# A change to a kernel

A Trainium2 kernel in raw Bass. Each change is traced through the code before it is run; then its result is given, and at the end why.

## The inputs

The reference program's inputs, by name, type and shape:

~~~text
x: float32 [8, 64, 256]
ctx_1024: float32 [8, 1024, 256]
mask_BxS2_bf1: bool [8, 1024]
L0_xattn_cos: float32 [1024, 32]
L0_xattn_sin: float32 [1024, 32]
L0_xattn_ln_lat_g: float32 [256]
L0_xattn_ln_lat_b: float32 [256]
L0_xattn_ln_ctx_g: float32 [256]
L0_xattn_ln_ctx_b: float32 [256]
L0_xattn_Wq: float32 [256, 1024]
L0_xattn_Wkv: float32 [256, 2048]
L0_xattn_Wo: float32 [1024, 256]
L0_xattn_bo: float32 [256]
L0_attn_Wq1: float32 [256, 256]
L0_attn_Wq2: float32 [256, 256]
L0_attn_Wk1: float32 [256, 256]
L0_attn_Wk2: float32 [256, 256]
L0_attn_Wv: float32 [512, 256]
L0_attn_Wc: float32 [256, 512]
L0_attn_gn_w: float32 [32]
L0_attn_gn_b: float32 [32]
L0_attn_gamma: float32 [32]
L0_attn_lq1: float32 [16, 1, 1]
L0_attn_lk1: float32 [16, 1, 1]
L0_attn_lq2: float32 [16, 1, 1]
L0_attn_lk2: float32 [16, 1, 1]
L0_ffn_w1_w: float32 [1024, 256]
L0_ffn_w1_s: float32 [1024]
L0_ffn_w2_w: float32 [1024, 256]
L0_ffn_w2_s: float32 [1024]
L0_ffn_h1_w: float32 [1024, 1024]
L0_ffn_h1_s: float32 [1024]
L0_ffn_h2_w: float32 [1024, 1024]
L0_ffn_h2_s: float32 [1024]
L0_ffn_w3_w: float32 [256, 1024]
L0_ffn_w3_s: float32 [256]
L1_xattn_g_x: float32 [256]
L1_xattn_b_x: float32 [256]
L1_xattn_g_l: float32 [256]
L1_xattn_b_l: float32 [256]
L1_xattn_Wq: float32 [256, 1024]
L1_xattn_Wkv: float32 [256, 2048]
L1_xattn_Wout: float32 [1024, 256]
L1_xattn_g_o: float32 [256]
L1_xattn_b_o: float32 [256]
L1_attn_Wq: float32 [256, 1024]
L1_attn_bq: float32 [1024]
L1_attn_Wkv: float32 [256, 256]
L1_attn_bkv: float32 [256]
L1_attn_Wo: float32 [1024, 256]
L1_ffn_gate_w: float32 [32, 256]
L1_ffn_gate_bias: float32 [32]
L1_ffn_expert_gate: float32 [32, 128, 256]
L1_ffn_expert_up: float32 [32, 128, 256]
L1_ffn_expert_down: float32 [32, 256, 128]
L1_ffn_shared_gate: float32 [256, 256]
L1_ffn_shared_up: float32 [256, 256]
L1_ffn_shared_down: float32 [256, 256]
~~~

## The kernel

This version passes the check below. Parts that the changes do not touch are left out, as marked.

~~~python
from contextlib import ExitStack
import numpy as np
import concourse.bass as bass
from concourse import mybir
F32 = mybir.dt.float32
F32R = mybir.dt.float32r
U8 = mybir.dt.uint8
ALU = mybir.AluOpType
ACT = mybir.ActivationFunctionType
AX = mybir.AxisListType
P = 128
B, N, S, D = 8, 64, 1024, 256
T = B * N
TT = T // P
KD = D // P
KT = S // P
H, DH = 16, 64
PAIRS = H * DH // P
STEPS = 2 * PAIRS
ITERS = B // 2
EPS = 1e-5
MASKED = -1e30
# ... lines 23 to 27 left out
class Chain:
    def __init__(self, engine, sem):
        self.engine, self.sem, self.base, self.n = engine, sem, 0, 0
# ... lines 31 to 40 left out
class Scope:
    def __init__(self, nc, name):
        self.nc, self.name, self.stack, self.sems = nc, name, ExitStack(), []
        self.opened = ExitStack()
# ... lines 45 to 60 left out
    def sb(self, name, shape, dt=F32):
        return self.stack.enter_context(self.nc.sbuf_tensor(f"{self.name}_{name}", shape, dt))
    def ps(self, name, shape, dt=F32):
        return self.stack.enter_context(self.nc.psum_tensor(f"{self.name}_{name}", shape, dt))
    def sem(self, name):
        self.sems.append(self.stack.enter_context(self.nc.semaphore(f"{self.name}_{name}")))
        return self.sems[-1]
# ... lines 68 to 77 left out
        last = v.bn_stats(n.stats[:, t, :], src[:, t, 0:D])
# ... lines 79 to 94 left out
        last = v.tensor_scalar(dst[:, t, 0:D], src[:, t, 0:D], n.mean[:, t:t + 1], n.rstd[:, t:t + 1],
                               ALU.subtract, ALU.mult)
# ... lines 97 to 99 left out
def phase_setup(nc, g, i):
    with Scope(nc, "setup") as sc:
        loaded, zeroed, done = sc.sem("loaded"), sc.sem("zeroed"), sc.sem("done")
# ... lines 103 to 115 left out
def phase_queries(nc, g, i, layer, wq, gain, shift):
    rope = layer == 0
    with Scope(nc, f"q{layer}") as sc:
# ... lines 119 to 122 left out
        zT = sc.sb("zT", [P, KD, T])
        qT, qrT = sc.sb("qT", [P, PAIRS, T]), sc.sb("qrT", [P, PAIRS, T])
        n = norm_tensors(sc, "n", TT)
        tps = sc.ps("tps", [P, KD, T])
        qps = sc.ps("qps", [P, 2, T])
        w_loaded, g_loaded = sc.sem("w_loaded"), sc.sem("g_loaded")
        chain_sem, stored = sc.sem("chain"), sc.sem("stored")
# ... lines 130 to 165 left out
        def _(a):
            norm_root(a, n, 1)
            norm_root(a, n, 2)
            for k in range(KD):
                a.wait_ge(turned, k + 1)
                a.activation(zT[:, k, :], tps[:, k, :], ACT.Copy).then_inc(turned_copied, 1)
# ... lines 172 to 181 left out
        def _(pe):
# ... lines 183 to 190 left out
            for p in range(PAIRS):
                if p >= 2:
                    pe.wait_ge(taken, p - 1)
                    if rope:
                        pe.wait_ge(taken_rot, p - 1)
                for k in range(KD):
# ... lines 197 to 214 stand in the diff
def need(engine, sem, value):
    if not isinstance(value, int) or value > 0:
        engine.wait_ge(sem, value)
def three(pe, out, left, right, start, stop):
    (lh, ll), (rh, rl) = left, right
    pe.matmul(out, lh, rh, start=start, stop=False)
    pe.matmul(out, lh, rl, start=False, stop=False)
    return pe.matmul(out, ll, rh, start=False, stop=stop)
class Context:
# ... lines 224 to 230 stand in the diff
        self.hiT, self.loT = ([sc.sb(f"ctxT_{k}{u}", [P, KD, tiles * P], F32R) for u in range(2)] for k in ("hi", "lo"))
        self.tps = sc.ps("tps", [P, KD, 2 * P])
        if layer == 0:
            self.n = norm_tensors(sc, "n", KT)
        self.loaded, self.tables = sc.sem("ctx_loaded"), sc.sem("tables_loaded")
        self.empty, self.applied, self.affine = sc.sem("empty"), sc.sem("applied"), sc.sem("affine")
        self.turned, self.turned_hi, self.turned_lo = sc.sem("turned"), sc.sem("turned_hi"), sc.sem("turned_lo")
        self.gained = sc.sem("gained")
        self.rows_hi, self.rows_lo = sc.sem("rows_hi"), sc.sem("rows_lo")
# ... lines 240 to 248 stand in the diff
        for u in range(2):
            pool.memset(self.hi[u][:, :, D:D + 2].bitcast(F32), 1.0)
            last = pool.memset(self.lo[u][:, :, D:D + 2].bitcast(F32), 0.0)
# ... lines 252 to 258 stand in the diff
        norm_stats(v, chain, self.n, self.raw, KT)
    def apply(self, v, chain, nth):
        g = self.g
        if self.layer == 0:
            n = self.n
            v.wait_ge(n.std_ready, nth + 1)
            chain(v.reciprocal(n.rstd[:, :], n.std[:, :]))
            v.tensor_copy(g.ctx_mean[:, nth, :], n.mean[:, :])
            v.tensor_copy(g.ctx_rstd[:, nth, :], n.rstd[:, :])
            mean, rstd = n.mean[:, :], n.rstd[:, :]
        else:
# ... lines 270 to 280 stand in the diff
        pool.tensor_tensor(tiles, tiles, self.shift[:, None, :].to_broadcast(wide), ALU.add).then_inc(self.affine, 1)
    def leading_rows(self, a, nth, u):
        a.wait_ge(self.affine, (KT // 2) * (nth + 1))
        a.activation(self.hi[u][:, :, 0:D], self.raw[:, :, :], ACT.Copy).then_inc(self.rows_hi, 1)
    def rest_rows(self, pool, nth, u):
# ... lines 286 to 302 stand in the diff
        a.activation(self.hiT[u][:, :, cols], of, ACT.Copy).then_inc(self.turned_hi, 1)
    def rest_turned(self, v, nth, u, r):
        cols, of = self.turned_cols(r)
        v.wait_ge(self.turned_hi, self.rounds * nth + r + 1)
# ... lines 307 to 326 stand in the diff
        a.activation(pr[:, :, :], pr[:, :, :], ACT.Exp).then_inc(self.exped, 1)
        need(a, self.summed, e - 1)
        a.wait_ge(self.exped, e + 1)
        a.activation(self.ph[j % 2][:, :, :], pr[:, :, :], ACT.Copy).then_inc(self.led, 1)
    def rest(self, engine, pr, it, j):
        engine.wait_ge(self.led, it * STEPS + j + 1)
        engine.tensor_tensor(self.pl[j % 2][:, :, :], pr[:, :, :], self.ph[j % 2][:, :, :].bitcast(F32),
                             ALU.subtract).then_inc(self.rested, 1)
    def sums(self, pe, it, j):
        e, u, ctx = it * STEPS + j, j // PAIRS % 2, self.ctx
        pe.wait_ge(self.rested, e + 1)
        need(pe, self.normed, e)
        if j % PAIRS == 0:
            pe.wait_ge(ctx.rows_lo, it * 2 + j // PAIRS + 1)
        for kt in range(ctx.tiles):
            last = three(pe, self.ups[:, 0:D + 2], (self.ph[j % 2][:, kt, :], self.pl[j % 2][:, kt, :]),
                         (ctx.hi[u][:, kt, :], ctx.lo[u][:, kt, :]), kt == 0, kt == ctx.tiles - 1)
        last.then_inc(self.summed, 1)
    def invert(self, v, it, j):
        e = it * STEPS + j
        v.wait_ge(self.summed, e + 1)
        need(v, self.normed, e - 1)
        v.reciprocal(self.inv[:, j % 2:j % 2 + 1], self.ups[:, D:D + 1]).then_inc(self.inverted, 1)
    def normalise(self, a, it, j):
        e = it * STEPS + j
# ... lines 352 to 384 stand in the diff
        of = of.rearrange("p h (b n) -> p h b n", n=N)
        for half in range(2):
            part = slice(DH * half, DH * half + DH)
            sp.dma_start(to[part, :, half * N:half * N + N], of[part, :, nth, :]).then_inc(loaded, 16)
# ... lines 389 to 396 left out
def phase_cross0(nc, g, i):
    CLIP, LAST = 11.0, 3
    with Scope(nc, "c0") as sc:
        wk_hi, wk_lo = (sc.sb(f"wk_{k}", [P, KD, H * DH], F32R) for k in ("hi", "lo"))
        wv = sc.sb("wv", [P, KD, H * DH])
        cos, sin = sc.sb("cos", [P, S]), sc.sb("sin", [P, S])
        qd = [sc.sb(f"qd{u}", [P, PAIRS, P]) for u in range(2)]
        qrd = [sc.sb(f"qrd{u}", [P, PAIRS, P]) for u in range(2)]
# ... lines 405 to 416 stand in the diff
        block = sc.block()
        @block.sync
        def _(sp):
            def blocks(nth, u):
                load_blocks(sp, ((qd[u], g.q), (qrd[u], g.qr)), blocks_loaded[u], s.scored, nth)
# ... lines 422 to 424 left out
            sp.dma_start(wk, rows(i.l0_wk)).then_inc(s.wk_loaded, 16)
# ... lines 426 to 429 left out
            sp.dma_start(wv[:, :, :], rows(i.l0_wv)).then_inc(s.wv_loaded, 16)
# ... lines 431 to 449 left out
        def _(v):
# ... lines 451 to 456 left out
            def clip(it, j):
                v.wait_ge(s.scored, it * STEPS + j + 1)
                need(v, w.rested, it * STEPS + j)
                v.tensor_scalar(pr[:, :, :], sps[:, :, :], CLIP, -CLIP, ALU.min, ALU.max).then_inc(s.clipped, 1)
            def step(it, j):
                nth, u, p = it * 2 + j // PAIRS + 1, (j // PAIRS + 1) % 2, j % PAIRS
                more = there(it, j + PAIRS)
# ... lines 464 to 475 left out
                if there(it, j - 1):
                    w.invert(v, it, j - 1)
            v.wait_ge(ctx.tables, 32)
            ctx.statistics(v, chain, 0)
            ctx.apply(v, chain, 0)
            v.wait_ge(s.wk_hi, 1)
            v.tensor_tensor(wk_lo[:, :, :], wk, wk_hi[:, :, :].bitcast(F32), ALU.subtract).then_inc(s.wk_lo, 1)
            for r in range(ctx.rounds):
# ... lines 484 to 490 stand in the diff
                nth, u, p = it * 2 + j // PAIRS + 1, (j // PAIRS + 1) % 2, j % PAIRS
                more = there(it, j + PAIRS)
# ... lines 493 to 501 stand in the diff
                    ctx.leading_turned(a, nth, u, p - 2)
                if there(it, j):
                    w.exp(a, pr, s.clipped, it, j)
                if there(it, j - 1):
                    w.normalise(a, it, j - 1)
            norm_root(a, ctx.n, 1)
            a.wait_ge(s.wk_loaded, 16)
            a.activation(wk_hi[:, :, :], wk, ACT.Copy).then_inc(s.wk_hi, 1)
# ... lines 510 to 516 stand in the diff
                e, u, p = it * STEPS + j, j // PAIRS % 2, j % PAIRS
                if p == 0:
                    pe.wait_ge(ctx.turned_lo, (it * 2 + j // PAIRS + 1) * ctx.rounds)
                need(pe, s.roped, e)
                cols = slice(p * P, (p + 1) * P)
                for half in range(2):
                    part = slice(half * 512, half * 512 + 512)
# ... lines 524 to 527 left out
            def scores(it, j):
                e, u, p = it * STEPS + j, j // PAIRS % 2, j % PAIRS
                if p == 0:
                    pe.wait_ge(blocks_loaded[u], (it + j // STEPS + 1) * 64)
                pe.wait_ge(s.roped, e + 1)
                need(pe, s.clipped, e)
                for kt in range(KT):
                    cols = slice(kt * P, kt * P + P)
                    pe.matmul(sps[:, kt, :], kc[j % 2][:, cols], qd[u][:, p, :], start=True, stop=False)
                    last = pe.matmul(sps[:, kt, :], ks[j % 2][:, cols], qrd[u][:, p, :], start=False, stop=True)
                last.then_inc(s.scored, 1)
            def step(it, j):
                nth, p = it * 2 + j // PAIRS + 1, j % PAIRS
                if there(it, j + 1):
                    keys(it, j + 1)
# ... lines 543 to 551 stand in the diff
                    w.sums(pe, it, j - 1)
            for r in range(ctx.rounds):
                ctx.turn(pe, 0, r)
# ... lines 555 to 561 stand in the diff
        ops = sc.ps("ops", [P, TT, 512])
        loaded, biased, out_done = sc.sem("loaded"), sc.sem("biased"), sc.sem("out_done")
        block = sc.block()
        @block.sync
        def _(sp):
            sp.dma_start(wo[:, :, :], rows(i.l0_wo)).then_inc(loaded, 16)
            sp.dma_start(bo[:, :], i.l0_bo).then_inc(loaded, 16)
        @block.vector
        def _(v):
            v.wait_ge(loaded, 32)
            v.tensor_tensor(g.x_tok[:, :, :], g.x_tok[:, :, :], bo[:, None, :].to_broadcast([P, TT, D]),
                            ALU.add).then_inc(biased, 1)
# ... lines 574 to 578 left out
        def _(pe):
            pe.wait_ge(loaded, 32)
# ... lines 581 to 588 left out
    m.tps = [sc.ps(f"{name}_tps{k}", [P, T]) for k in range(KD)]
    m.normed, m.turned, m.copied = (sc.sem(f"{name}_{k}") for k in ("normed", "turned", "copied"))
# ... lines 591 to 605 left out
def phase_attn0(nc, g, i):
    HS, HH = 16, 8
# ... lines 608 to 610 left out
    with Scope(nc, "a0") as sc:
        wqk = sc.sb("wqk", [P, 4, KD, D])
        wv, wc = sc.sb("wv", [P, KD, 2 * D]), sc.sb("wc", [P, C4, D])
# ... lines 614 to 627 left out
        sps = [sc.ps(f"sps{u}", [P, 2, HH, N]) for u in range(2)]
# ... lines 629 to 661 left out
        def _(v):
# ... lines 663 to 671 left out
            for b in range(B):
                v.wait_ge(s.projected, 8 + b + 1)
                src = pps[b % 2].rearrange("p (h c e) -> p h c e", c=2, e=32)
                for c in range(2):
                    part = slice(N * c, N * c + N)
# ... lines 677 to 710 left out
            wide = [P, C4 * B, N]
# ... lines 712 to 818 left out
def phase_ffn0(nc, g, i):
    F = 1024
    M = F // P
    with Scope(nc, "f0") as sc:
# ... lines 823 to 876 left out
        def _(pe):
# ... lines 878 to 889 left out
            for layer, (w, src, loaded, ready) in enumerate(((h1, ha, s.h1_loaded, s.hidden), (h2, hb, s.h2_loaded, s.gelued))):
                pe.wait_ge(loaded, 16)
# ... lines 892 to 902 left out
            for t in range(TT):
# ... lines 904 to 908 left out
                    last = pe.matmul(up[t % 2][:, 0:D], ha[:, k, t * P:(t + 1) * P], w3[:, k, :],
                                     start=(k == 0), stop=(k == M - 1))
# ... lines 911 to 941 stand in the diff
            sp.dma_start(ctx.shift[:, :], i.l1_ctx_b).then_inc(ctx.tables, 16)
            sp.dma_start(mask8[:, :, :], i.mask).then_inc(ctx.tables, 16)
            sp.wait_ge(s.zeroed, 1)
            blocks(0, 0)
            sp.dma_start(wk[:, :, :], rows(i.l1_wkT)).then_inc(s.w_loaded, 16)
            sp.dma_start(wv[:, :, :], rows(i.l1_wv)).then_inc(s.w_loaded, 16)
            load_batches(sp, ctx, blocks)
        @block.gpsimd
        def _(pool):
            ctx.constants(pool)
# ... lines 952 to 1112 stand in the diff
        res, resn = sc.sb("res", [P, TT, D]), sc.sb("resn", [P, TT, D])
        n = norm_tensors(sc, "n", TT)
        ops = sc.ps("ops", [P, TT, 512])
        loaded, chain_sem, out_done = sc.sem("loaded"), sc.sem("chain"), sc.sem("out_done")
        block = sc.block()
        @block.sync
        def _(sp):
            sp.dma_start(wo[:, :, :], rows(i.l1_wo)).then_inc(loaded, 16)
            sp.dma_start(og[:, :], i.l1_out_g).then_inc(loaded, 16)
            sp.dma_start(ob[:, :], i.l1_out_b).then_inc(loaded, 16)
        @block.vector
        def _(v):
# ... lines 1125 to 1131 left out
            wide = [P, TT, D]
            v.wait_ge(loaded, 48)
# ... lines 1134 to 1147 left out
def phase_attn1(nc, g, i):
    HN, HD = 8, P
    UNITS = TT
    HP = HN // 2
    with Scope(nc, "a1") as sc:
# ... lines 1153 to 1164 left out
        sps = [sc.ps(f"sps{u}", [P, 2, HP, N]) for u in range(2)]
# ... lines 1166 to 1178 left out
        def _(v):
# ... lines 1180 to 1204 left out
            def normalise(unit):
                v.wait_ge(s.exped, unit + 1)
                of = sm[unit % 2]
                chain(v.tensor_reduce(su[:, :, :], of[:, :, :, :], AX.X, ALU.add))
                chain(v.reciprocal(rs[:, :, :], su[:, :, :]))
                v.tensor_tensor(of[:, :, :, :], of[:, :, :, :], rs[:, :, :, None].to_broadcast([P, 2, HP, N]),
                                ALU.mult).then_inc(s.probs, 1)
# ... lines 1212 to 1220 left out
        def _(a):
            turned_norm_scalar(a, m)
            def exp(unit):
                a.wait_ge(s.shifted, unit + 1)
                a.activation(sm[unit % 2][:, :, :, :], sm[unit % 2][:, :, :, :], ACT.Exp).then_inc(s.exped, 1)
# ... lines 1226 to 1239 left out
        def _(pe):
# ... lines 1241 to 1260 left out
            def scores(unit):
                if unit >= 2:
                    pe.wait_ge(s.shifted, unit - 1)
                for b in range(2):
                    for h in range(HP):
                        q = qT[:, 2 * unit + b, 2 * h:2 * h + 2, :].rearrange("p h n -> p (h n)")
                        last = pe.matmul(sps[unit % 2][:, b, h, :], q, kT[:, 2 * unit + b, :], start=True, stop=True)
                last.then_inc(s.scored, 1)
# ... lines 1269 to 1296 left out
def phase_experts(nc, g, i):
    E, GROUPS, PER, TOP_GROUPS = EXPERTS, 4, EXPERTS // 4, 2
    ALL = E + 2
    RING = 4
    with Scope(nc, "e1") as sc:
# ... lines 1302 to 1304 left out
        score, choice, masked, left = (sc.sb(k, [P, TT, E]) for k in ("score", "choice", "masked", "left"))
        best = sc.sb("best", [P, TT, GROUPS, 8])
        gsum, rank, gmask = (sc.sb(k, [P, TT, GROUPS]) for k in ("gsum", "rank", "gmask"))
        more, same = sc.sb("more", [P, TT, GROUPS, GROUPS]), sc.sb("same", [P, TT, GROUPS, GROUPS])
# ... lines 1309 to 1317 left out
        loaded = [sc.sem(f"loaded{u}") for u in range(RING)]
# ... lines 1319 to 1337 left out
        def _(v):
# ... lines 1339 to 1349 left out
            wide = [P, TT, GROUPS, GROUPS]
# ... lines 1351 to 1381 left out
            def add(e, u):
# ... lines 1383 to 1459 left out
def build(nc, i, o, only=range(6)):
    with Scope(nc, "g") as sc:
# ... lines 1462 to 1466 left out
        g.lat = nc.dram_tensor("lat", (B, N, D), F32, kind="Internal").ap()
# ... lines 1468 to 1470 left out
                g.zT = sx.sb("zT", [P, PAIRS, T])
# ... lines 1472 to 1480 left out
                g.zT = sx.sb("zT", [P, PAIRS, T])
# ... lines 1482 to 1488 left out
def laid_out(a):
    wide = lambda v: np.ascontiguousarray(np.broadcast_to(v, (P, v.shape[-1])))
# ... lines 1491 to 1551 left out
~~~

## The check

Each version is built for the chip and then run in the instruction-level simulator with its race detector on. The run must end, and the outputs must be finite and agree with the reference within bounds. A version can fail by a data race, a semaphore race, a deadlock, NaN or inf, wrong values, a read of memory that it has not written, or a refusal by the build. The simulator fills memory that was never written with NaN and refuses most reads of bytes that still belong to an earlier tile. The race detector takes semaphore waits and drains, with what follows from them, as order. Queue order serves between TensorE's matmuls and transposes, except in the row-tile case below; on another engine it does not order a compute instruction's write after an earlier compute instruction's read, whatever the distance. It also counts as data races, when nothing orders them, two engines on one PSUM bank and 32-partition quadrant, reads included; two matmuls from different row tiles of one tiling mode into one bank and quadrant; and two Pool instructions in which different Q7 cores both read or both write the same 16 partitions, the cores being counted from each operand's start partition. A wait on an engine's compute instruction covers its earlier compute instructions. Most reads of SBUF or PSUM bytes last written under another tensor's name are refused, padding included.

## Change 1, to the kernel above

~~~diff
--- before.py
+++ after.py
@@ -197,18 +197,18 @@
                     last = pe.matmul(qps[:, p % 2, :], w[:, k, p * P:(p + 1) * P], zT[:, k, :],
                                      start=(k == 0), stop=(k == KD - 1))
                 last.then_inc(projected, 1)
-def pipelined(engine, step, lead, chain=None, per_iteration=0):
+def pipelined(engine, step, lead, steps, chain=None, per_iteration=0):
     for j in range(lead):
         step(0, j)
     before = chain.n if chain else 0
     with engine.Fori(0, ITERS - 1) as it:
         if chain:
             chain.enter(it, per_iteration)
-        for j in range(lead, lead + STEPS):
+        for j in range(lead, lead + steps):
             step(it, j)
         if chain:
             chain.leave(before, per_iteration, ITERS - 1)
-    for j in range(lead, lead + STEPS):
+    for j in range(lead, lead + steps):
         step(ITERS - 1, j)
 def there(it, j):
     return not isinstance(it, int) or 0 <= STEPS * it + j < B * PAIRS
@@ -224,7 +224,8 @@
     def __init__(self, g, i, layer, sc):
         self.g, self.i, self.layer = g, i, layer
         self.tiles = tiles = KT + layer
-        self.rounds = -(-tiles // 2)
+        self.first = layer
+        self.rounds = KT // 2 + layer
         self.raw = sc.sb("raw", [P, tiles, D])
         self.gain, self.shift = sc.sb("gain", [P, D]), sc.sb("shift", [P, D])
         self.hi, self.lo = ([sc.sb(f"ctx_{k}{u}", [P, tiles, D + 2], F32R) for u in range(2)] for k in ("hi", "lo"))
@@ -240,9 +241,9 @@
     def load(self, sp, nth):
         need(sp, self.turned, self.rounds * nth)
         need(sp, self.rows_lo, nth)
-        sp.dma_start(self.raw[:, 0:KT, :], self.i.ctx[nth].rearrange("(p k) d -> p k d", k=KT)).then_inc(self.loaded, 16)
+        sp.dma_start(self.raw[:, self.first:, :], self.i.ctx[nth].rearrange("(p k) d -> p k d", k=KT)).then_inc(self.loaded, 16)
         if self.layer:
-            sp.dma_start(self.raw[0:N, KT, :], self.g.lat[nth]).then_inc(self.loaded, 16)
+            sp.dma_start(self.raw[0:N, 0, :], self.g.lat[nth]).then_inc(self.loaded, 16)
     def wait_loaded(self, engine, nth):
         engine.wait_ge(self.loaded, 16 * (1 + self.layer) * (nth + 1))
     def constants(self, pool):
@@ -252,7 +253,7 @@
         last.then_inc(self.empty, 1)
         pool.wait_ge(self.empty, 1)
         if self.layer:
-            pool.memset(self.raw[N:P, KT, :], 0.0).then_inc(self.empty, 1)
+            pool.memset(self.raw[N:P, 0, :], 0.0).then_inc(self.empty, 1)
             pool.wait_ge(self.empty, 2)
     def statistics(self, v, chain, nth):
         self.wait_loaded(v, nth)
@@ -270,11 +271,12 @@
             self.wait_loaded(v, nth)
             mean, rstd = g.ctx_mean[:, nth, :], g.ctx_rstd[:, nth, :]
         for t in range(KT):
-            last = v.tensor_scalar(self.raw[:, t, :], self.raw[:, t, :], mean[:, t:t + 1], rstd[:, t:t + 1],
+            tile = self.raw[:, self.first + t, :]
+            last = v.tensor_scalar(tile, tile, mean[:, t:t + 1], rstd[:, t:t + 1],
                                    ALU.subtract, ALU.mult)
         last.then_inc(self.applied, 1)
     def shifts(self, pool, nth, r):
-        wide, tiles = [P, 2, D], self.raw[:, 2 * r:2 * r + 2, :]
+        wide, tiles = [P, 2, D], self.raw[:, self.first + 2 * r:self.first + 2 * r + 2, :]
         pool.wait_ge(self.applied, nth + 1)
         pool.tensor_tensor(tiles, tiles, self.gain[:, None, :].to_broadcast(wide), ALU.mult).then_inc(self.gained, 1)
         pool.wait_ge(self.gained, (KT // 2) * nth + r + 1)
@@ -286,17 +288,23 @@
         pool.wait_ge(self.rows_hi, nth + 1)
         pool.tensor_tensor(self.lo[u][:, :, 0:D], self.raw[:, :, :], self.hi[u][:, :, 0:D].bitcast(F32),
                            ALU.subtract).then_inc(self.rows_lo, 1)
+    def turned_tiles(self, r):
+        start = self.first + 2 * (r - self.first)
+        return range(max(start, 0), start + 2)
     def turn(self, pe, nth, r):
-        pe.wait_ge(self.affine, (KT // 2) * nth + min(r + 1, KT // 2))
+        if r < self.first:
+            pe.wait_ge(self.applied, nth + 1)
+        else:
+            pe.wait_ge(self.affine, (KT // 2) * nth + r - self.first + 1)
         need(pe, self.turned_lo, self.rounds * nth + r)
         for k in range(KD):
-            for c in range(min(2, self.tiles - 2 * r)):
-                last = pe.transpose(self.tps[:, k, c * P:c * P + P], self.raw[:, 2 * r + c, k * P:(k + 1) * P],
+            for c, t in enumerate(self.turned_tiles(r)):
+                last = pe.transpose(self.tps[:, k, c * P:c * P + P], self.raw[:, t, k * P:(k + 1) * P],
                                     self.g.ident[:, :])
         last.then_inc(self.turned, 1)
     def turned_cols(self, r):
-        width = P * min(2, self.tiles - 2 * r)
-        return slice(2 * r * P, 2 * r * P + width), self.tps[:, :, 0:width]
+        tiles = self.turned_tiles(r)
+        return slice(tiles[0] * P, (tiles[-1] + 1) * P), self.tps[:, :, 0:len(tiles) * P]
     def leading_turned(self, a, nth, u, r):
         cols, of = self.turned_cols(r)
         a.wait_ge(self.turned, self.rounds * nth + r + 1)
@@ -307,20 +315,18 @@
         v.tensor_tensor(self.loT[u][:, :, cols], of, self.hiT[u][:, :, cols].bitcast(F32),
                         ALU.subtract).then_inc(self.turned_lo, 1)
 class Weighted:
-    def __init__(self, g, sc, ctx, wv, zT, zps):
-        self.g, self.ctx, self.wv, self.zT, self.zps = g, ctx, wv, zT, zps
+    def __init__(self, g, sc, ctx, wv, uT, uTps, zps):
+        self.g, self.ctx, self.wv, self.uT, self.uTps, self.zps = g, ctx, wv, uT, uTps, zps
+        self.zT = g.zT
         tiles = ctx.tiles
         self.ph, self.pl = ([sc.sb(f"p{k}{u}", [P, tiles, P], F32R) for u in range(2)] for k in "hl")
         self.inv = sc.sb("inv", [P, 2])
         self.un = [sc.sb(f"un{u}", [P, D]) for u in range(2)]
-        self.uT = [sc.sb(f"uT{u}", [P, KD, P]) for u in range(2)]
         self.ups = sc.ps("ups", [P, 512])
-        self.uTps = sc.ps("uTb", [P, 512])[:, 0:KD * P].rearrange("p (k q) -> p k q", k=KD)
-        for_sem = lambda k: sc.sem(k)
-        self.exped, self.led, self.rested = for_sem("exped"), for_sem("led"), for_sem("rested")
-        self.summed, self.inverted, self.normed = for_sem("summed"), for_sem("inverted"), for_sem("normed")
-        self.sumsT, self.sumsT_copied = for_sem("sumsT"), for_sem("sumsT_copied")
-        self.valued, self.valued_copied = for_sem("valued"), for_sem("valued_copied")
+        self.exped, self.led, self.rested = sc.sem("exped"), sc.sem("led"), sc.sem("rested")
+        self.summed, self.inverted, self.normed = sc.sem("summed"), sc.sem("inverted"), sc.sem("normed")
+        self.sumsT, self.sumsT_copied = sc.sem("sumsT"), sc.sem("sumsT_copied")
+        self.valued, self.valued_copied = sc.sem("valued"), sc.sem("valued_copied")
     def exp(self, a, pr, ready, it, j):
         e = it * STEPS + j
         a.wait_ge(ready, e + 1)
@@ -352,33 +358,37 @@
         a.wait_ge(self.inverted, e + 1)
         need(a, self.sumsT, e - 1)
         a.activation(self.un[j % 2][:, :], self.ups[:, 0:D], ACT.Copy, scale=self.inv[:, j % 2:j % 2 + 1]).then_inc(self.normed, 1)
-    def turn_sums(self, pe, it, j):
-        e = it * STEPS + j
-        pe.wait_ge(self.normed, e + 1)
+    def turn_sums(self, pe, it, first, count):
+        e = it * STEPS + first
+        pe.wait_ge(self.normed, e + count)
         need(pe, self.sumsT_copied, e)
-        for k in range(KD):
-            last = pe.transpose(self.uTps[:, k, :], self.un[j % 2][:, k * P:(k + 1) * P], self.g.ident[:, :])
-        last.then_inc(self.sumsT, 1)
-    def copy_sumsT(self, a, it, j):
-        e = it * STEPS + j
-        a.wait_ge(self.sumsT, e + 1)
-        need(a, self.valued, e - 1)
-        a.activation(self.uT[j % 2][:, :, :], self.uTps, ACT.Copy).then_inc(self.sumsT_copied, 1)
-    def values(self, pe, it, j):
-        e, p = it * STEPS + j, j % PAIRS
-        pe.wait_ge(self.sumsT_copied, e + 1)
+        for c in range(count):
+            for k in range(KD):
+                last = pe.transpose(self.uTps[:, c, k, :], self.un[(first + c) % 2][:, k * P:(k + 1) * P], self.g.ident[:, :])
+        last.then_inc(self.sumsT, count)
+    def copy_sumsT(self, a, it, first, count):
+        e = it * STEPS + first
+        a.wait_ge(self.sumsT, e + count)
+        need(a, self.valued, e - count * (len(self.uT) - 1))
+        a.activation(self.uT[first // count % len(self.uT)][:, :, :, :], self.uTps, ACT.Copy).then_inc(self.sumsT_copied, count)
+    def values(self, pe, it, first, count):
+        e = it * STEPS + first
+        pe.wait_ge(self.sumsT_copied, e + count)
         need(pe, self.valued_copied, e)
-        for k in range(KD):
-            last = pe.matmul(self.zps, self.wv[:, k, p * P:(p + 1) * P], self.uT[j % 2][:, k, :],
-                             start=(k == 0), stop=(k == KD - 1))
-        last.then_inc(self.valued, 1)
-    def copy_values(self, a, it, j):
-        zTb = self.zT[:, :, :].rearrange("p h (b n) -> p h b n", n=N)
-        a.wait_ge(self.valued, it * STEPS + j + 1)
+        for c in range(count):
+            p = (first + c) % PAIRS
+            for k in range(KD):
+                last = pe.matmul(self.zps[:, c, :], self.wv[:, k, p * P:(p + 1) * P],
+                                 self.uT[first // count % len(self.uT)][:, c, k, :], start=(k == 0), stop=(k == KD - 1))
+        last.then_inc(self.valued, count)
+    def copy_values(self, a, it, first, count):
+        zTb, p = self.zT[:, :, :].rearrange("p h (b n) -> p h b n", n=N), first % PAIRS
+        a.wait_ge(self.valued, it * STEPS + first + count)
         for half in range(2):
             part = slice(DH * half, DH * half + DH)
-            last = a.activation(zTb[part, j % PAIRS, it * 2 + j // PAIRS, :], self.zps[part, half * N:half * N + N], ACT.Copy)
-        last.then_inc(self.valued_copied, 1)
+            last = a.activation(zTb[part, p:p + count, it * 2 + first // PAIRS, :],
+                                self.zps[part, :, half * N:half * N + N], ACT.Copy)
+        last.then_inc(self.valued_copied, count)
 def load_blocks(sp, pairs, loaded, scored, nth):
     need(sp, scored, PAIRS * (nth - 1))
     for to, of in pairs:
@@ -405,12 +415,14 @@
         kc = [sc.sb(f"kc{u}", [P, S]) for u in range(2)]
         ks = [sc.sb(f"ks{u}", [P, S]) for u in range(2)]
         pr = sc.sb("pr", [P, KT, P])
-        zT, wk = g.zT, g.zT[:, 0:4, :].rearrange("p (k a) t -> p k (a t)", k=KD)
+        wk = g.zT[:, 0:4, :].rearrange("p (k a) t -> p k (a t)", k=KD)
         ctx = Context(g, i, 0, sc)
         kps = sc.ps("kps", [P, S])
         sps = sc.ps("sps", [P, KT, P])
-        zb = sc.ps("zb", [P, 512])
-        w = Weighted(g, sc, ctx, wv, zT, zb[:, 0:P])
+        uTb, zb = sc.ps("uTb", [P, 512]), sc.ps("zb", [P, 512])
+        uT = [sc.sb(f"uT{u}", [P, 1, KD, P]) for u in range(2)]
+        w = Weighted(g, sc, ctx, wv, uT, uTb[:, 0:KD * P].rearrange("p (c k q) -> p c k q", c=1, k=KD),
+                     zb[:, 0:P].rearrange("p (c q) -> p c q", c=1))
         s = Names(**{name: sc.sem(name) for name in (
             "wk_loaded wk_hi wk_lo wv_loaded rope_loaded chain zeroed keys roped scored clipped").split()})
         blocks_loaded = [sc.sem(f"blocks_loaded{u}") for u in range(2)]
@@ -484,7 +496,7 @@
                 ctx.rest_turned(v, 0, 0, r)
             v.wait_ge(s.rope_loaded, 32)
             rope(0, 0)
-            pipelined(v, step, LAST, chain, 2 * 4)
+            pipelined(v, step, LAST, STEPS, chain, 2 * 4)
         @block.scalar
         def _(a):
             def step(it, j):
@@ -493,9 +505,9 @@
                 if p == 0 and more:
                     norm_root(a, ctx.n, nth + 1)
                 if there(it, j - 3):
-                    w.copy_values(a, it, j - 3)
+                    w.copy_values(a, it, j - 3, 1)
                 if there(it, j - 2):
-                    w.copy_sumsT(a, it, j - 2)
+                    w.copy_sumsT(a, it, j - 2, 1)
                 if p == 4 and more:
                     ctx.leading_rows(a, nth, u)
                 if 2 <= p <= 5 and more:
@@ -510,7 +522,7 @@
             for r in range(ctx.rounds):
                 ctx.leading_turned(a, 0, 0, r)
             ctx.leading_rows(a, 0, 0)
-            pipelined(a, step, LAST)
+            pipelined(a, step, LAST, STEPS)
         @block.tensor
         def _(pe):
             def keys(it, j):
@@ -543,9 +555,9 @@
                 if there(it, j):
                     scores(it, j)
                 if there(it, j - 3):
-                    w.values(pe, it, j - 3)
+                    w.values(pe, it, j - 3, 1)
                 if there(it, j - 2):
-                    w.turn_sums(pe, it, j - 2)
+                    w.turn_sums(pe, it, j - 2, 1)
                 if 2 <= p <= 5 and there(it, j + PAIRS):
                     ctx.turn(pe, nth, p - 2)
                 if there(it, j - 1):
@@ -555,7 +567,7 @@
             pe.wait_ge(s.wk_lo, 1)
             pe.wait_ge(s.wv_loaded, 16)
             keys(0, 0)
-            pipelined(pe, step, LAST)
+            pipelined(pe, step, LAST, STEPS)
 def phase_out0(nc, g, i):
     with Scope(nc, "o0") as sc:
         wo, bo = sc.sb("wo", [P, PAIRS, D]), sc.sb("bo", [P, D])
@@ -911,31 +923,39 @@
                 last.then_inc(s.out_done, 1)
 def phase_cross1(nc, g, i):
     K9 = KT + 1
-    LAST = 4
+    QQ = 2 * P
+    CHUNKS = (K9 + 1) // 2
+    BANKS = 3
+    PER_BATCH = PAIRS // 2
+    PER_ITER = 2 * PER_BATCH
+    LAST = 2
     with Scope(nc, "c1") as sc:
         wk, wv = sc.sb("wk", [P, PAIRS, D]), sc.sb("wv", [P, KD, H * DH])
         mask8, maskb = sc.sb("mask8", [P, B, KT], U8), sc.sb("maskb", [P, B, K9])
         qd = [sc.sb(f"qd{u}", [P, PAIRS, P]) for u in range(2)]
-        qh, ql = ([sc.sb(f"q{k}{u}", [P, KD, P], F32R) for u in range(2)] for k in "hl")
-        pr = [sc.sb(f"pr{u}", [P, K9, P]) for u in range(2)]
-        top = [sc.sb(f"top{u}", [P, P]) for u in range(2)]
-        peak = sc.sb("peak", [P, 1])
-        peaks = [sc.sb(f"peaks{u}", [P, P]) for u in range(2)]
+        qh, ql = ([sc.sb(f"q{k}{u}", [P, KD, QQ], F32R) for u in range(2)] for k in "hl")
+        pr = [sc.sb(f"pr{u}", [P, K9, QQ]) for u in range(2)]
+        top, peak, peaks = sc.sb("top", [P, QQ]), sc.sb("peak", [P, 2]), sc.sb("peaks", [P, 2, P])
         ctx = Context(g, i, 1, sc)
-        sps = sc.ps("sps", [P, 12, P])
-        qb, mb = (sc.ps(k, [P, 512]) for k in ("qb", "mb"))
-        qaps = qb[:, 0:KD * P].rearrange("p (k q) -> p k q", k=KD)
-        topT, peakb = mb[:, 0:P], mb[:, P:2 * P]
-        w = Weighted(g, sc, ctx, wv, g.zT, qb[:, KD * P:KD * P + P])
+        sps = sc.ps("sps", [P, BANKS, 2, QQ])
+        qb, mb, uTb = (sc.ps(k, [P, 512]) for k in ("qb", "mb", "uTb"))
+        qaps = qb[:, :].rearrange("p (k q) -> p k q", k=KD)
+        topT, peakb = mb[:, 0:QQ].rearrange("p (c q) -> p c q", c=2), mb[:, QQ:2 * QQ].rearrange("p (c q) -> p c q", c=2)
+        w = Weighted(g, sc, ctx, wv, [sc.sb("uT", [P, 2, KD, P])],
+                     uTb[:, :].rearrange("p (c k q) -> p c k q", c=2, k=KD), topT)
         s = Names(**{name: sc.sem(name) for name in (
             "w_loaded chain zeroed absorbed absorbed_hi absorbed_lo scored masked topped topT peaked "
             "spread shifted").split()})
         blocks_loaded = [sc.sem(f"blocks_loaded{u}") for u in range(2)]
         block = sc.block()
+        def when(j):
+            return j // PER_BATCH + 1, (j // PER_BATCH + 1) % 2, j % PER_BATCH
+        def part(j, c):
+            return pr[j % 2][:, :, c * P:(c + 1) * P]
         @block.sync
         def _(sp):
             def blocks(nth, u):
-                load_blocks(sp, ((qd[u], g.q),), blocks_loaded[u], s.scored, nth)
+                load_blocks(sp, ((qd[u], g.q),), blocks_loaded[u], s.absorbed, nth)
             sp.wait_ge(ctx.empty, 2)
             ctx.load(sp, 0)
             sp.dma_start(ctx.gain[:, :], i.l1_ctx_g).then_inc(ctx.tables, 16)
@@ -952,161 +972,198 @@
             pool.memset(qd[0][:, :, :], 0.0)
             pool.memset(qd[1][:, :, :], 0.0).then_inc(s.zeroed, 1)
             def step(it, j):
-                nth, u, p = it * 2 + j // PAIRS + 1, (j // PAIRS + 1) % 2, j % PAIRS
-                more = there(it, j + PAIRS)
-                if p < KT // 2 and more:
-                    ctx.shifts(pool, nth, p)
-                if there(it, j - 1):
-                    w.rest(pool, pr[(j - 1) % 2], it, j - 1)
-                if p == 5 and more:
-                    ctx.rest_rows(pool, nth, u)
+                nth, u, q = when(j)
+                more = there(it, 2 * j + PAIRS)
+                for c in range(2):
+                    if there(it, 2 * j - 2):
+                        w.rest(pool, part(j - 1, c), it, 2 * j - 2 + c)
+                    if 1 <= q <= 2 and more:
+                        ctx.shifts(pool, it * 2 + nth, 2 * (q - 1) + c)
+                if q == 3 and more:
+                    ctx.rest_rows(pool, it * 2 + nth, u)
             pool.wait_ge(ctx.tables, 48)
             for r in range(KT // 2):
                 ctx.shifts(pool, 0, r)
             ctx.rest_rows(pool, 0, 0)
-            pipelined(pool, step, LAST)
+            pipelined(pool, step, LAST, PER_ITER)
         @block.vector
         def _(v):
             chain = Chain(v, s.chain)
             def rest_absorbed(it, j):
-                v.wait_ge(s.absorbed_hi, it * STEPS + j + 1)
+                v.wait_ge(s.absorbed_hi, it * PER_ITER + j + 1)
                 v.tensor_tensor(ql[j % 2][:, :, :], qaps, qh[j % 2][:, :, :].bitcast(F32),
                                 ALU.subtract).then_inc(s.absorbed_lo, 1)
             def masked(it, j):
-                e = it * STEPS + j
-                v.wait_ge(s.scored, e + 1)
-                need(v, w.rested, e - 1)
-                v.tensor_tensor(pr[j % 2][:, :, :], sps[:, 0:K9, :],
-                                maskb[:, it * 2 + j // PAIRS, :, None].to_broadcast([P, K9, P]),
-                                ALU.add).then_inc(s.masked, 1)
+                e = it * PER_ITER + j
+                need(v, w.rested, (e - 1) * 2)
+                for c in range(CHUNKS):
+                    tiles = slice(2 * c, min(2 * c + 2, K9))
+                    count = tiles.stop - tiles.start
+                    v.wait_ge(s.scored, e * CHUNKS + c + 1)
+                    v.tensor_tensor(pr[j % 2][:, tiles, :], sps[:, c % BANKS, 0:count, :],
+                                    maskb[:, it * 2 + j // PER_BATCH, tiles, None].to_broadcast([P, count, QQ]),
+                                    ALU.add).then_inc(s.masked, 1)
             def top_of(it, j):
-                e = it * STEPS + j
-                v.wait_ge(s.masked, e + 1)
-                need(v, s.topT, e - 1)
-                v.tensor_reduce(top[j % 2][:, :], pr[j % 2][:, :, :].rearrange("p k q -> p q k"), AX.X,
+                e = it * PER_ITER + j
+                v.wait_ge(s.masked, (e + 1) * CHUNKS)
+                need(v, s.topT, e)
+                v.tensor_reduce(top[:, :], pr[j % 2][:, :, :].rearrange("p k q -> p q k"), AX.X,
                                 ALU.max).then_inc(s.topped, 1)
             def peak_of(it, j):
-                e = it * STEPS + j
+                e = it * PER_ITER + j
                 v.wait_ge(s.topT, e + 1)
                 chain(v.tensor_reduce(peak[:, :], topT, AX.X, ALU.max))
-                need(v, s.spread, e - 1)
-                v.tensor_scalar(peaks[j % 2][:, :], g.ident[:, :], peak[:, 0:1], None, ALU.mult).then_inc(s.peaked, 1)
+                need(v, s.spread, e)
+                v.tensor_tensor(peaks[:, :, :], g.ident[:, None, :].to_broadcast([P, 2, P]),
+                                peak[:, :, None].to_broadcast([P, 2, P]), ALU.mult).then_inc(s.peaked, 1)
             def shift_by_peak(it, j):
-                v.wait_ge(s.spread, it * STEPS + j + 1)
-                v.tensor_tensor(pr[j % 2][:, :, :], pr[j % 2][:, :, :], peakb[:, None, :].to_broadcast([P, K9, P]),
-                                ALU.subtract).then_inc(s.shifted, 1)
+                v.wait_ge(s.spread, it * PER_ITER + j + 1)
+                for c in range(2):
+                    v.tensor_tensor(part(j, c), part(j, c), peakb[:, None, c, :].to_broadcast([P, K9, P]),
+                                    ALU.subtract).then_inc(s.shifted, 1)
             def step(it, j):
-                nth, u, p = it * 2 + j // PAIRS + 1, (j // PAIRS + 1) % 2, j % PAIRS
-                more = there(it, j + PAIRS)
-                if there(it, j + 1):
+                nth, u, q = when(j)
+                more = there(it, 2 * j + PAIRS)
+                if there(it, 2 * j):
+                    masked(it, j)
+                if q == 3 and more:
+                    ctx.rest_turned(v, it * 2 + nth, u, 3)
+                if there(it, 2 * j):
+                    top_of(it, j)
+                if there(it, 2 * j - 2):
+                    w.invert(v, it, 2 * j - 2)
+                if there(it, 2 * j):
+                    peak_of(it, j)
+                if 1 <= q and more:
+                    ctx.rest_turned(v, it * 2 + nth, u, (0, 1, 4)[q - 1])
+                if there(it, 2 * j + 2):
                     rest_absorbed(it, j + 1)
-                if 3 <= p and more:
-                    ctx.rest_turned(v, nth, u, p - 3)
-                if p == 0 and more:
-                    ctx.apply(v, chain, nth)
-                if there(it, j - 1):
-                    shift_by_peak(it, j - 1)
-                if there(it, j):
-                    masked(it, j)
-                    top_of(it, j)
-                if there(it, j - 2):
-                    w.invert(v, it, j - 2)
-                if there(it, j):
-                    peak_of(it, j)
-            v.memset(maskb[0:N, :, KT], 0.0)
-            v.memset(maskb[N:P, :, KT], MASKED)
+                if there(it, 2 * j - 2):
+                    w.invert(v, it, 2 * j - 1)
+                if there(it, 2 * j):
+                    shift_by_peak(it, j)
+                if q == 2 and more:
+                    ctx.rest_turned(v, it * 2 + nth, u, 2)
+                if q == 0 and more:
+                    ctx.apply(v, chain, it * 2 + nth)
+            v.memset(maskb[0:N, :, 0], 0.0)
+            v.memset(maskb[N:P, :, 0], MASKED)
             v.wait_ge(ctx.tables, 48)
-            chain(v.tensor_scalar(maskb[:, :, 0:KT], mask8[:, :, :], -1.0, -MASKED, ALU.add, ALU.mult))
+            chain(v.tensor_scalar(maskb[:, :, 1:K9], mask8[:, :, :], -1.0, -MASKED, ALU.add, ALU.mult))
             ctx.apply(v, chain, 0)
             for r in range(ctx.rounds):
                 ctx.rest_turned(v, 0, 0, r)
             rest_absorbed(0, 0)
-            pipelined(v, step, LAST, chain, STEPS)
+            pipelined(v, step, LAST, PER_ITER, chain, PER_ITER)
         @block.scalar
         def _(a):
             def lead_absorbed(it, j):
-                e = it * STEPS + j
-                a.wait_ge(s.absorbed, e + 1)
-                need(a, s.scored, e - 1)
+                e = it * PER_ITER + j
+                a.wait_ge(s.absorbed, 2 * (e + 1))
+                need(a, s.scored, (e - 1) * CHUNKS)
                 a.activation(qh[j % 2][:, :, :], qaps, ACT.Copy).then_inc(s.absorbed_hi, 1)
             def step(it, j):
-                nth, u, p = it * 2 + j // PAIRS + 1, (j // PAIRS + 1) % 2, j % PAIRS
-                more = there(it, j + PAIRS)
-                if there(it, j + 1):
+                nth, u, q = when(j)
+                more = there(it, 2 * j + PAIRS)
+                if there(it, 2 * j - 2):
+                    w.exp(a, part(j - 1, 0), s.shifted, it, 2 * j - 2)
+                if there(it, 2 * j - 4):
+                    w.copy_sumsT(a, it, 2 * j - 4, 2)
+                if q == 3 and more:
+                    ctx.leading_turned(a, it * 2 + nth, u, 3)
+                if there(it, 2 * j - 2):
+                    w.exp(a, part(j - 1, 1), s.shifted, it, 2 * j - 1)
+                if there(it, 2 * j - 4):
+                    w.copy_values(a, it, 2 * j - 4, 2)
+                if q == 3 and more:
+                    ctx.leading_rows(a, it * 2 + nth, u)
+                if there(it, 2 * j - 2):
+                    w.normalise(a, it, 2 * j - 2)
+                if 1 <= q and more:
+                    ctx.leading_turned(a, it * 2 + nth, u, (0, 1, 4)[q - 1])
+                if there(it, 2 * j + 2):
                     lead_absorbed(it, j + 1)
-                if 3 <= p and more:
-                    ctx.leading_turned(a, nth, u, p - 3)
-                if there(it, j - 3):
-                    w.normalise(a, it, j - 3)
-                if there(it, j - 4):
-                    w.copy_values(a, it, j - 4)
-                if there(it, j - 3):
-                    w.copy_sumsT(a, it, j - 3)
-                if there(it, j - 1):
-                    w.exp(a, pr[(j - 1) % 2], s.shifted, it, j - 1)
-                if p == 4 and more:
-                    ctx.leading_rows(a, nth, u)
+                if there(it, 2 * j - 2):
+                    w.normalise(a, it, 2 * j - 1)
+                if q == 2 and more:
+                    ctx.leading_turned(a, it * 2 + nth, u, 2)
             for r in range(ctx.rounds):
                 ctx.leading_turned(a, 0, 0, r)
             lead_absorbed(0, 0)
             ctx.leading_rows(a, 0, 0)
-            pipelined(a, step, LAST)
+            pipelined(a, step, LAST, PER_ITER)
         @block.tensor
         def _(pe):
             def absorb(it, j):
-                e, u, p = it * STEPS + j, j // PAIRS % 2, j % PAIRS
-                if p == 0:
-                    pe.wait_ge(blocks_loaded[u], (it + j // STEPS + 1) * 32)
-                need(pe, w.valued_copied, e - LAST - 1)
+                e, u = it * PER_ITER + j, j // PER_BATCH % 2
+                if j % PER_BATCH == 0:
+                    pe.wait_ge(blocks_loaded[u], (it + j // PER_ITER + 1) * 32)
                 need(pe, s.absorbed_lo, e)
-                for k in range(KD):
-                    last = pe.matmul(qaps[:, k, :], wk[:, p, k * P:(k + 1) * P], qd[u][:, p, :], start=True, stop=True)
-                last.then_inc(s.absorbed, 1)
-            def scores(it, j):
-                e, u, p = it * STEPS + j, j // PAIRS % 2, j % PAIRS
-                if p == 0:
-                    pe.wait_ge(ctx.turned_lo, (it * 2 + j // PAIRS + 1) * ctx.rounds)
-                pe.wait_ge(s.absorbed_lo, e + 1)
-                need(pe, s.masked, e)
-                for kt in range(K9):
-                    cols = slice(kt * P, (kt + 1) * P)
+                for c in range(2):
+                    p = (2 * j + c) % PAIRS
                     for k in range(KD):
-                        last = three(pe, sps[:, kt, :], (ctx.hiT[u][:, k, cols], ctx.loT[u][:, k, cols]),
-                                     (qh[j % 2][:, k, :], ql[j % 2][:, k, :]), k == 0, k == KD - 1)
-                last.then_inc(s.scored, 1)
+                        last = pe.matmul(qaps[:, k, c * P:(c + 1) * P], wk[:, p, k * P:(k + 1) * P], qd[u][:, p, :],
+                                         start=True, stop=True)
+                last.then_inc(s.absorbed, 2)
+            def scores(it, j, chunks):
+                e, u = it * PER_ITER + j, j // PER_BATCH % 2
+                if j % PER_BATCH == 0 and chunks[0] == 0:
+                    pe.wait_ge(ctx.turned_lo, (it * 2 + j // PER_BATCH + 1) * ctx.rounds)
+                if chunks[0] == 0:
+                    pe.wait_ge(s.absorbed_lo, e + 1)
+                for c in chunks:
+                    need(pe, s.masked, e * CHUNKS + (c - BANKS + 1 if c >= BANKS else (-1, 0, -2)[c]))
+                    for t in range(2 * c, min(2 * c + 2, K9)):
+                        cols = slice(t * P, (t + 1) * P)
+                        for k in range(KD):
+                            last = three(pe, sps[:, c % BANKS, t % 2, :], (ctx.hiT[u][:, k, cols], ctx.loT[u][:, k, cols]),
+                                         (qh[j % 2][:, k, :], ql[j % 2][:, k, :]), k == 0, k == KD - 1)
+                    last.then_inc(s.scored, 1)
             def turn_top(it, j):
-                e = it * STEPS + j
+                e = it * PER_ITER + j
                 pe.wait_ge(s.topped, e + 1)
-                need(pe, s.shifted, e)
-                pe.transpose(topT, top[j % 2][:, :], g.ident[:, :]).then_inc(s.topT, 1)
+                need(pe, s.shifted, 2 * e)
+                need(pe, w.valued_copied, 2 * (e - 1))
+                for c in range(2):
+                    last = pe.transpose(topT[:, c, :], top[:, c * P:(c + 1) * P], g.ident[:, :])
+                last.then_inc(s.topT, 1)
             def spread(it, j):
-                pe.wait_ge(s.peaked, it * STEPS + j + 1)
-                pe.matmul(peakb, g.ones[:, :], peaks[j % 2][:, :], start=True, stop=True).then_inc(s.spread, 1)
+                pe.wait_ge(s.peaked, it * PER_ITER + j + 1)
+                pe.matmul(peakb, g.ones[:, :], peaks[:, :, :], start=True, stop=True).then_inc(s.spread, 1)
             def step(it, j):
-                nth, p = it * 2 + j // PAIRS + 1, j % PAIRS
-                if there(it, j + 1):
+                nth, u, q = when(j)
+                more = there(it, 2 * j + PAIRS)
+                if there(it, 2 * j):
+                    scores(it, j, range(2))
+                if there(it, 2 * j - 4):
+                    w.turn_sums(pe, it, 2 * j - 4, 2)
+                if q == 3 and more:
+                    ctx.turn(pe, it * 2 + nth, 3)
+                if there(it, 2 * j):
+                    scores(it, j, range(2, CHUNKS))
+                if there(it, 2 * j - 4):
+                    if there(it, 2 * j - 2):
+                        pe.wait_ge(s.shifted, 2 * (it * PER_ITER + j))
+                    w.values(pe, it, 2 * j - 4, 2)
+                if there(it, 2 * j - 2):
+                    w.sums(pe, it, 2 * j - 2)
+                if there(it, 2 * j):
+                    turn_top(it, j)
+                if 1 <= q and more:
+                    ctx.turn(pe, it * 2 + nth, (0, 1, 4)[q - 1])
+                if there(it, 2 * j + 2):
                     absorb(it, j + 1)
-                if there(it, j):
-                    scores(it, j)
-                if there(it, j - 1):
-                    spread(it, j - 1)
-                if there(it, j - 4):
-                    if there(it, j + 1):
-                        pe.wait_ge(s.absorbed_lo, it * STEPS + j + 2)
-                    w.values(pe, it, j - 4)
-                if there(it, j - 3):
-                    w.turn_sums(pe, it, j - 3)
-                if there(it, j - 2):
-                    w.sums(pe, it, j - 2)
-                if 2 <= p <= 6 and there(it, j + PAIRS):
-                    ctx.turn(pe, nth, p - 2)
-                if there(it, j):
-                    turn_top(it, j)
+                if there(it, 2 * j - 2):
+                    w.sums(pe, it, 2 * j - 1)
+                if there(it, 2 * j):
+                    spread(it, j)
+                if q == 2 and more:
+                    ctx.turn(pe, it * 2 + nth, 2)
             for r in range(ctx.rounds):
                 ctx.turn(pe, 0, r)
             pe.wait_ge(s.w_loaded, 32)
             absorb(0, 0)
-            pipelined(pe, step, LAST)
+            pipelined(pe, step, LAST, PER_ITER)
 def phase_out1(nc, g, i):
     with Scope(nc, "o1") as sc:
         wo, og, ob = sc.sb("wo", [P, PAIRS, D]), sc.sb("og", [P, D]), sc.sb("ob", [P, D])
~~~

### Trace

1. The hunks, in order.
 - `pipelined` takes `steps`.
 - `Context`: the latent tile moves from raw tile 8 to tile 0 (`first = layer`). `load`, the `memset`, `apply`, `shifts`, `turn` and `turned_cols` follow.
 - `Weighted`: uT, uTps and zps are passed in; four methods take `first, count` and increment by `count`.
 - Cross0: the same with count 1.
 - Cross1: two head pairs per step (QQ = 256), 8 steps per iteration, lead 2; scores in 5 chunks over 3 banks; zps shares bank mb with topT and peakb; single top, peaks and uT; new orders on the Pool, VectorE, ScalarE and TensorE queues.

2. Loop bounds. Lead steps are j = 0, 1, the loop runs j = 2..9, and the tail runs it = 3, j = 2..9. `there(3, 2*j)` stops at j = 8; j = 8 runs exp and sums 14 and 15; j = 9 runs pair 14. Every stage gets all 64 units. One chain increment per step (`peak_of`) gives 8 per iteration, as `PER_ITER` states; layer 1 `apply` has none. Cross0 passes STEPS as before.

3. Context tiles. With first = 1, `turned_tiles`: r=0 gives tile 0, r=1 gives 1..2, r=4 gives 7..8. `shifts(r)` covers 1+2r and 2+2r, so turn r needs shift r-1: the wait is `4*nth + r`, correct. For r=0, tile 0 is unscaled and waits `applied`, whose engine waited for both loads. Layer 0 gives 4nth+r+1, as before. Rows 64..127 of tile 0: memset, `empty` 2, then the load, in order. maskb column 0 now carries the latent mask and 1..8 the context mask.

4. Does a turn use a tile early? The order on TensorE, ScalarE and VectorE is q1: r0; q2: r1, r2; q3: r3, r4. Shifts 0 and 1 run at q1, 2 and 3 at q2, so turn 3 at q3 finds affine 4nth+3. `apply` at the end of q0 precedes all. The next load waits turned 5nth and rows_lo nth, both reached at the preceding q3.

5. Are hi and hiT overwritten while read? hiT[u] is first rewritten at q1, after a `turned` wait on a TensorE instruction behind batch nth-2's last scores. hi[u] is rewritten at q3 by `leading_rows`, after `exp(2j-1)` waited summed 2j-2; the last sums of nth-2 ran at q0. lo follows rows_hi. Closed.

6. Scores banks: chunks 0..4 use banks 0,1,2,0,1. Chunk 0 needs chunk 3 of step e-1 read: 5(e-1)+4 = 5e-1; chunk 1 needs 5e; chunk 2 needs 5e-2; chunks 3 and 4 need 5e+1 and 5e+2. The code's `(-1, 0, -2)[c]` and `c - BANKS + 1` match. At e=0 the values are not positive and `need` skips them. Tile 8 sits alone in chunk 4, slot 0, and `masked` reads count 1.

7. Bank mb has three users, and the Trainium skill's PSUM page makes any two engines on one bank and quadrant a collision, reads included. In step j, `values(2j-4)` follows a wait on shifted 2e, so VectorE has finished both reads of step j-1. `turn_top(j)` waits valued_copied 2(e-1), exactly the pair just written (total 2(e-2)+2), so ScalarE is out. `peak_of` waits topT; `spread` waits peaked; shift waits spread. At j=8 the shifted wait is still present (unit 14 exists); at j=9 VectorE has no further access. Each value group is started and finished before the other starts, so clearing the bank's bits harms no partial sum.

8. Other single buffers. `top`: VectorE needs topT e. `peaks`: needs spread e. `peak`: its last reader raised peaked, which spread waited, and VectorE waited spread before the next reduce. uT: `need(valued, e - 2*0)` = e, all earlier pairs read. uTb (512 columns, one bank): `sumsT_copied` e. un: normalise(2j-2) needs sumsT 2j-3, met at 2j-2 by the turn of pair 2j-4.

9. pr[j%2]: `masked` needs rested 2(e-1), both halves of step j-2. Exp waits shifted 2j-1 then 2j, one increment per half; the halves are disjoint columns. ph[0] at e = 2j-2 needs summed 2j-3, which is sums(2j-4). pl follows led.

10. qb is now all qaps, 512 columns, one bank. `absorb` needs absorbed_lo e; ScalarE waits absorbed 2(e+1); VectorE waits absorbed_hi. qh reuse needs scored 5(e-1), step e-2 complete. qd reload waits absorbed 8(nth-1): eight per batch, correct.

11. Cycles at q3, j=3. TensorE: chunks 0-1, turn_sums(2), turn 3, chunks 2-4, values(2), sums(4), turn_top(3). ScalarE: exp 4, copy_sumsT, leading_turned 3, exp 5, copy_values, leading_rows. VectorE: masked, rest_turned 3, top_of, invert 4, peak_of. turn 3 needs turned_lo for r2, which ends VectorE step 2; r4 needs r3, done before top_of. exp 5 needs summed 4, from step 2. turn_top needs only top_of, shift(2) and copy_values(2), each earlier. Then sums(5) needs normalise(4), which needs invert 4, before peak_of. spread needs peaked; shift follows invert 5. No cycle. `load_batches` is left out, but its printed waits are all met by earlier steps under either order of its two loads.

12. Operands and space. Each VectorE input pair holds at most one PSUM tensor; Pool touches only SBUF. copy_values moves [64, 2, 64] both sides. PSUM: sps 3, qb, mb, uTb, ups, tps: 8 banks. SBUF grows about 13 KiB; printed cross1 tensors sum to about 161,400 bytes and g's visible ones to about 22,000, against about 208 KiB, leaving tens of KiB.

13. A matmul or activation now raises a semaphore by 2. The skill's overview lists compute increments as 1. Every counter has one incrementing engine and every wait value is consistent with jumps of 2, so only a build refusal could follow; the printed code shows no such refusal.

14. Forecast: the riskiest new access is `values` writing zps in mb, closed by `pe.wait_ge(s.shifted, 2 * (it * PER_ITER + j))` and by `turn_top`'s wait on `valued_copied`. No fault was found; the increment of 2 and the unprinted lines leave the remaining doubt. A pass is expected.

Verdict before the run: it passes the check (chance of passing: 79 in 100).

### Result

The version passed the check.

## Why change 1 passed

A near version deadlocked:

~~~text
DeadlockException: Deadlock detected!
simulate(): machine quiescent with 7 timeline(s) still parked — deadlock:
  Core 0: SP waits for PE, PE waits for SP.
  The program has branches, so an instruction said to be still to come may never run.
  Core 0: SP is stuck at I-11325 (FusedRegOps, just before kernel.py:398): c1_absorbed (Sem239) is 12 and must be >= 16. PE I-7814 (Matmult, kernel.py:1099) adds 1 on each pass of its loop, and PE is stuck in that loop at I-8011; 12 more instructions would add to it.
[cut]
~~~

From that version to this one (the hunks that bear on the fault; 5 others are left out):

~~~diff
--- before.py
+++ after.py
@@ -1057,5 +1060,5 @@
             def lead_absorbed(it, j):
                 e = it * PER_ITER + j
-                a.wait_ge(s.absorbed, e + 1)
+                a.wait_ge(s.absorbed, 2 * (e + 1))
                 need(a, s.scored, (e - 1) * CHUNKS)
                 a.activation(qh[j % 2][:, :, :], qaps, ACT.Copy).then_inc(s.absorbed_hi, 1)
@@ -1099,12 +1105,13 @@
                         last = pe.matmul(qaps[:, k, c * P:(c + 1) * P], wk[:, p, k * P:(k + 1) * P], qd[u][:, p, :],
                                          start=True, stop=True)
-                last.then_inc(s.absorbed, 1)
-            def scores(it, j):
+                last.then_inc(s.absorbed, 2)
+            def scores(it, j, chunks):
                 e, u = it * PER_ITER + j, j // PER_BATCH % 2
-                if j % PER_BATCH == 0:
+                if j % PER_BATCH == 0 and chunks[0] == 0:
                     pe.wait_ge(ctx.turned_lo, (it * 2 + j // PER_BATCH + 1) * ctx.rounds)
-                pe.wait_ge(s.absorbed_lo, e + 1)
-                for c in range(CHUNKS):
-                    need(pe, s.masked, e * CHUNKS + (c - BANKS if c >= BANKS else (0, 1, -1 - CHUNKS + BANKS)[c] - 1) + 1)
+                if chunks[0] == 0:
+                    pe.wait_ge(s.absorbed_lo, e + 1)
+                for c in chunks:
+                    need(pe, s.masked, e * CHUNKS + (c - BANKS + 1 if c >= BANKS else (-1, 0, -2)[c]))
                     for t in range(2 * c, min(2 * c + 2, K9)):
                         cols = slice(t * P, (t + 1) * P)
~~~

The delicate place is the reuse of `qd[u]`. `load_blocks` makes SP wait for `PAIRS * (nth - 1)`, that is 8(nth - 1), and cross1 now passes it `s.absorbed`. One `absorb` call covers two head pairs, so a batch has only `PER_BATCH` = 4 calls. `last.then_inc(s.absorbed, 2)` restores 8 per batch, and `a.wait_ge(s.absorbed, 2 * (e + 1))` matches it. Loading batch 3 into `qd[1]` waits for 16, reached once batches 0 and 1 are absorbed.

The near version had `last.then_inc(s.absorbed, 1)`. Batches 0 to 2 then give 12, and SP wanted 16: the message's "is 12 and must be >= 16". The next `absorb`, step e = 12, opens batch 3 and waits for `blocks_loaded[1]` at 64, which needs that very load. The message says PE waits for SP without printing PE's semaphore, so that pair is likely. The load for batch 2 needed 8, which batches 0 and 1 supplied, so the hang came one batch later. The deciding rule comes from the code: a wait value and its increments must use one unit, here pairs.

The printed near diff also splits `scores` into chunk ranges and changes its waits on `masked`, and five hunks are left out; whether any of these changes matters alone is not run.

On a chip. No chip run of this version is shown, and a pass in the simulator leaves that open.

The trace in hindsight. The forecast was right. Step 10 decided it: "qd reload waits absorbed 8(nth-1): eight per batch, correct", which is 4 calls times 2. Step 6 has one false remark: "At e=0 the values are not positive and `need` skips them". That holds for chunks 0, 1 and 2 (-1, 0, -2), but chunks 3 and 4 give 1 and 2, so those waits are issued, as they must be for banks 0 and 1. The finding is unaffected. The result settles step 13's doubt: increments of 2 were accepted by the build. Step 11's remark on `load_batches` rested on left-out lines; the run ended, so that order causes no hang here.

To carry over. When a step starts to cover two units, check each shared helper that still counts in the old unit, here `load_blocks` with `PAIRS * (nth - 1)`, against the new increment per call and the calls per batch.
